# A change to a kernel

A Trainium2 kernel in raw Bass. Each change is traced through the code before it is run; then its result is given, and at the end why.

## The inputs

The reference program's inputs, by name, type and shape:

~~~text
x: float32 [2, 512, 128]
ctx_1024: float32 [2, 77, 128]
mask_1x1xSxS2_ik0: int32 [1, 1, 512, 77]
mask_1x1xSxS2_fk1: float32 [1, 1, 512, 77]
mask_BxS2_bk0: bool [2, 77]
L0_ffn_w_gate: float32 [384, 128]
L0_ffn_w_up: float32 [384, 128]
L0_ffn_w_down: float32 [128, 384]
L1_xattn_Wq: float32 [128, 128]
L1_xattn_bq: float32 [128]
L1_xattn_Wk: float32 [128, 128]
L1_xattn_bk: float32 [128]
L1_xattn_Wv: float32 [128, 128]
L1_xattn_bv: float32 [128]
L1_xattn_Wo: float32 [128, 128]
L1_xattn_bo: float32 [128]
L1_ffn_ln1_weight: float32 [128]
L1_ffn_ln1_bias: float32 [128]
L1_ffn_ln2_weight: float32 [128]
L1_ffn_ln2_bias: float32 [128]
L1_ffn_qkv_weight: float32 [256, 128]
L1_ffn_proj_weight: float32 [128, 128]
L1_ffn_router_weight: float32 [128, 8]
L1_ffn_moe_w1: float32 [8, 128, 512]
L1_ffn_moe_w2: float32 [8, 512, 128]
L2_xattn_Wq: float32 [128, 128]
L2_xattn_bq: float32 [128]
L2_xattn_Wk: float32 [128, 128]
L2_xattn_bk: float32 [128]
L2_xattn_Wv: float32 [128, 128]
L2_xattn_bv: float32 [128]
L2_xattn_Wo: float32 [128, 128]
L2_xattn_bo: float32 [128]
L2_ffn_Wqkv: float32 [6, 128, 3072]
L2_ffn_q_scale: float32 [6, 64]
L2_ffn_k_scale: float32 [6, 64]
L2_ffn_Wo: float32 [6, 1024, 128]
L2_ffn_ln_g: float32 [6, 128]
L2_ffn_ln_b: float32 [6, 128]
L2_ffn_W1: float32 [6, 128, 682]
L2_ffn_b1: float32 [6, 682]
L2_ffn_W2: float32 [6, 341, 128]
L2_ffn_b2: float32 [6, 128]
L3_xattn_g1: float32 [128]
L3_xattn_b1: float32 [128]
L3_xattn_g2: float32 [128]
L3_xattn_b2: float32 [128]
L3_xattn_Wq: float32 [128, 1024]
L3_xattn_Wkv: float32 [128, 2048]
L3_xattn_Wout: float32 [1024, 128]
L3_ffn_gamma: float32 [128]
L3_ffn_beta: float32 [128]
L3_ffn_router_w: float32 [8, 128]
L3_ffn_W1: float32 [8, 128, 512]
L3_ffn_W2: float32 [8, 512, 128]
~~~

## The kernel

This version passes the check below. Parts that the changes do not touch are left out, as marked.

~~~python
from contextlib import ExitStack
import numpy as np
import concourse.bass as bass
from concourse import mybir
F32 = mybir.dt.float32
# ... lines 6 to 11 stand in the diff
X = mybir.AxisListType.X
PARTS = 8
P = 128
B = 2
S = 512
T = B * S
NT = T // P
KC = 77
H = 16
EPS = 1e-5
BIG = 1e30
NEG = -1e30
SEG = 8
SC = S // SEG
STEPS = KC + SEG - 1
ROWS = SEG + KC + SEG
DH = P // H
HK = H * KC
HKC = -(-HK // P)
HKP = HKC * P
HGROUPS = ((0, 6), (6, 6), (12, 4))
E = 8
FF = 512
CAP = -(-T * 2 * 5 // (E * 4))
assert CAP == 320
DEPTH = 6
D2 = 64
WIN = 32
INNER = H * D2
FFI = 341
GUESS = float(0x5f3759df - 2 ** 30 - 2 ** 22)
QW = 384
QMAX = 32767.0
MAGIC = 1.5 * 2.0 ** 23
class Tally:
    def __init__(self):
        self.seen = {}
    def __call__(self, who, sem):
        key = (who, sem.name)
        self.seen[key] = self.seen.get(key, 0) + 1
        return self.seen[key]
def build(nc, io):
    ctx = ExitStack()
    n = Tally()
    def sem(name):
        return ctx.enter_context(nc.semaphore(name))
    def sb(name, shape, dt=F32, at=None):
        return (at or ctx).enter_context(nc.sbuf_tensor(name, shape, dt))
    def dram(name, shape, dt=F32):
        return nc.dram_tensor(name, shape, dt, kind="Internal").ap()
    def view(ap, offset, dims):
        return bass.AP(tensor=ap.tensor, offset=offset, ap=dims)
    PS = ctx.enter_context(nc.psum_tensor("PS", [P, 8, 512], F32))
    x = sb("x", [P, B, S])
    xn = sb("xn", [P, B, S])
    xc = sb("xc", [P, B, S])
    sq = sb("sq", [P, B, S])
    rstd = sb("rstd", [P, 2, NT])
    root = sb("root", [P, 1])
    cst = sb("cst", [P, C_ALL])
    vec = sb("vec", [P, V_ALL])
    row = sb("row", [1, R_ALL])
    ctxT = sb("ctxT", [P, B * KC])
    ctxN = sb("ctxN", [KC, B, P])
    def const(name):
        a, w = C_AT[name]
        return cst[:, a:a + w]
    def column(name):
        a = V_AT[name][0]
        return vec[:, a:a + 1]
    ident = const("ident")
    loaded = sem("loaded")
    x_ready = sem("x_ready")
    vec_step = sem("vec_step")
    LOADS = 2
    context_loaded = sem("context_loaded")
    CONTEXT_LOADS = 4
    table_loaded = sem("table_loaded")
    class Chain:
        def __init__(self, s, who="dve"):
            self.s, self.who = s, who
        def step(self, ins):
            ins.then_inc(self.s, 1)
            self.at = n(self.who, self.s)
        def link(self, eng, ins):
            ins.then_inc(self.s, 1)
            eng.wait_ge(self.s, n(self.who, self.s))
    order = Chain(vec_step)
    class Norm:
        def __init__(self, tag, parts=(0, 1), banks=(6, 7), chain=None):
            self.parts, self.banks, self.chain = parts, banks, chain or order
            self.mean_ready = sem(tag + "_mean_ready")
            self.centred = sem(tag + "_centred")
            self.squared = sem(tag + "_squared")
            self.var_ready = sem(tag + "_var_ready")
            self.std_ready = sem(tag + "_std_ready")
            self.rstd_ready = sem(tag + "_rstd_ready")
            self.spread_ready = sem(tag + "_spread_ready")
            self.normed = sem(tag + "_normed")
            self.uses = {}
        def wait(self, eng, who, halves=2):
            eng.wait_ge(self.normed, 2 * (self.uses[who] - 1) + halves)
        BLOCKS = S // P
        def pe(self, pe, src, src_ready):
            self.uses["pe"] = self.uses.get("pe", 0) + 1
            for b in self.parts:
                if src_ready is not None:
                    pe.wait_ge(src_ready, n("pe", src_ready))
                pe.matmul(PS[:, self.banks[b], :], const("mean"), src[:, b, :], start=True, stop=True)\
                  .then_inc(self.mean_ready, 1)
            for b in self.parts:
                pe.wait_ge(self.squared, n("pe", self.squared))
                for j in range(self.BLOCKS):
                    at = self.BLOCKS * b + j
                    mm = pe.matmul(PS[:, self.banks[self.parts[0]], at:at + 1], sq[:, b, P * j:P * j + P],
                                   const("mean")[:, 0:1], start=True, stop=True)
            mm.then_inc(self.var_ready, 1)
            pe.wait_ge(self.rstd_ready, n("pe", self.rstd_ready))
            for b in self.parts:
                for j in range(self.BLOCKS):
                    at = self.BLOCKS * b + j
                    mm = pe.transpose(PS[:, self.banks[b], P * j:P * j + P],
                                      rstd[:, 1, at:at + 1].broadcast_to([P, P]), ident)
                mm.then_inc(self.spread_ready, 1)
        def act(self, act):
            self.uses["act"] = self.uses.get("act", 0) + 1
            act.activation(root[:, :], const("eps"), ACT.Sqrt)
            for b in self.parts:
                act.wait_ge(self.centred, n("act", self.centred))
                act.activation(sq[:, b, :], xc[:, b, :], ACT.Square).then_inc(self.squared, 1)
            act.wait_ge(self.var_ready, n("act", self.var_ready))
            act.activation(rstd[:, 0, :], PS[:, self.banks[self.parts[0]], 0:B * self.BLOCKS], ACT.Sqrt,
                           bias=const("eps")).then_inc(self.std_ready, 1)
        def dve(self, dve, src, dst, gamma=None, beta=None):
            self.uses["dve"] = self.uses.get("dve", 0) + 1
            c = self.chain
            for b in self.parts:
                dve.wait_ge(self.mean_ready, n("dve", self.mean_ready))
                dve.tensor_tensor(xc[:, b, :], src[:, b, :], PS[:, self.banks[b], :], ALU.subtract)\
                   .then_inc(self.centred, 1)
            dve.wait_ge(self.std_ready, n("dve", self.std_ready))
            dve.reciprocal(rstd[:, 1, :], rstd[:, 0, :]).then_inc(self.rstd_ready, 1)
            for b in self.parts:
                dve.wait_ge(self.spread_ready, n("dve", self.spread_ready))
                if gamma is None:
                    dve.tensor_tensor(dst[:, b, :], xc[:, b, :], PS[:, self.banks[b], :], ALU.mult)\
                       .then_inc(self.normed, 1)
                else:
                    c.link(dve, dve.tensor_tensor(xc[:, b, :], xc[:, b, :], PS[:, self.banks[b], :],
                                                  ALU.mult))
                    dve.tensor_scalar(dst[:, b, :], xc[:, b, :], gamma, beta, ALU.mult, ALU.add)\
                       .then_inc(self.normed, 1)
    norm = Norm("ln")
    class Align:
        OUT = ((0, 56, 0, 49), (56, STEPS, 49, KC))
        PATH = ((64, KC), (40, 64), (0, 40))
        def __init__(self):
            at = self.stack = ExitStack()
            self.aa = sb("al_aa", [KC, B], at=at)
            self.ctxm2 = sb("al_ctxm2", [P, B * KC], at=at)
            self.dist = sb("al_dist", [KC, B, S], at=at)
            self.big = sb("al_big", [KC, B, S + 1], at=at)
            self.skew = sb("al_skew", [32, STEPS, SC], at=at)
            self.hist = sb("al_hist", [32, STEPS + 1, SC + 1], at=at)
            self.low = sb("al_low", [32, SC], at=at)
            self.cur = sb("al_cur", [KC, B, S + 1], at=at)
# ... lines 178 to 184 stand in the diff
            self.c1 = sb("al_c1", [P, B * KC], at=early)
            self.c2 = sb("al_c2", [P, B * KC], at=early)
# ... lines 187 to 194 stand in the diff
            self.costs = dram("al_costs", [B, ROWS, S])
            self.big_set = sem("al_big_set")
            self.aa_ready = sem("al_aa_ready")
            self.xsq = sem("al_xsq")
            self.prod_ready = sem("al_prod_ready")
            self.d2_ready = sem("al_d2_ready")
            self.dist_ready = sem("al_dist_ready")
            self.skew_in = sem("al_skew_in")
            self.scan_done = sem("al_scan_done")
            self.shifted = sem("al_shifted")
            self.ctxm2_ready = sem("al_ctxm2_ready")
            self.costs_out = sem("al_costs_out")
            self.rows_in = sem("al_rows_in")
# ... lines 208 to 214 stand in the diff
            self.cmask_in = sem("al_cmask_in")
            self.cn_ready = sem("al_cn_ready")
        def strip(self, b, k0, k1):
            return view(self.costs, (b * ROWS + 1 + k0) * S + (SEG - 1) * SC,
                        [[S - SC, SEG], [S, k1 - k0], [1, SC]])
        def skew_load(self, eng, b):
            for i in range(SEG):
                j = SEG - 1 - i
                eng.dma_start(self.skew[SEG * b + i:SEG * b + i + 1, j:j + KC, :],
# ... lines 224 to 233 stand in the diff
            self.skew_load(sp, 0)
            attend1.vb_sp(sp)
            for c, (k0, k1, r0, r1) in enumerate(self.OUT):
                sp.wait_ge(self.scan_done, k1 + 1)
                for b in range(B):
                    sp.dma_start(self.strip(b, k0, k1), self.hist[SEG * b:SEG * b + SEG, k0 + 1:k1 + 1, 1:])\
                      .then_inc(self.costs_out, 16)
                sp.wait_ge(self.costs_out, 32 * c + 32)
                for b in range(B):
                    sp.dma_start(self.cur[r0:r1, b, 1:], self.costs[b, SEG + r0:SEG + r1, :]).then_inc(self.rows_in, 16)
                    a, z = max(r0, 1), r1
                    sp.dma_start(self.big[a:z, b, 1:], self.costs[b, SEG + a - 1:SEG + z - 1, :])\
                      .then_inc(self.rows_in, 16)
            sp.wait_ge(self.enter_ready, 1)
            self.path_load(sp, 0)
        def act(self, act):
            act.wait_ge(context_loaded, 16 * CONTEXT_LOADS)
            for b in range(B):
                act.activation(self.dist[:, b, 0:P], ctxN[:, b, :], ACT.Square,
                               accum_out=self.aa[:, b:b + 1]).then_inc(self.aa_ready, 1)
            norm.wait(act, "act")
            for b in range(B):
                act.activation(sq[:, b, :], xn[:, b, :], ACT.Square).then_inc(self.xsq, 1)
            for b in range(B):
                act.wait_ge(self.d2_ready, b + 1)
                act.activation(self.dist[:, b, :], self.t0[:, b, :], ACT.Sqrt).then_inc(self.dist_ready, 1)
            act.wait_ge(self.big_set, 3)
            act.wait_ge(self.dist_ready, 2)
            self.skew_load(act, 1)
# ... lines 263 to 268 stand in the diff
                    pe.wait_ge(self.ctxm2_ready, 1)
                pe.wait_ge(self.xsq, b + 1)
                pe.matmul(PS[0:KC, b, :], const("one")[:, 0:KC], sq[:, b, :], start=True, stop=False)
                pe.matmul(PS[0:KC, b, :], self.ctxm2[:, KC * b:KC * b + KC], xn[:, b, :],
# ... lines 273 to 280 stand in the diff
                  .then_inc(self.sum_ready, 1)
        def ctx_pe(self, pe):
            pe.matmul(PS[:, 6, 0:B * KC], const("mean"), ctxT[:, :], start=True, stop=True).then_inc(norm.mean_ready, 1)
            pe.wait_ge(norm.squared, n("pe", norm.squared))
            pe.matmul(PS[:, 6, 256:256 + B * KC], const("mean"), self.c1[:, :], start=True, stop=True)\
              .then_inc(norm.var_ready, 1)
        def ctx_act(self, act):
            act.wait_ge(norm.var_ready, n("act", norm.var_ready))
            act.activation(self.c2[:, :], PS[:, 6, 256:256 + B * KC], ACT.Sqrt, bias=const("eps"))\
               .then_inc(norm.std_ready, 1)
        def ctx_dve(self, dve):
            dve.wait_ge(norm.mean_ready, n("dve", norm.mean_ready))
            order.link(dve, dve.tensor_tensor(self.c0[:, :], ctxT[:, :], PS[:, 6, 0:B * KC], ALU.subtract))
            dve.tensor_tensor(self.c1[:, :], self.c0[:, :], self.c0[:, :], ALU.mult).then_inc(norm.squared, 1)
        def ctx_out_dve(self, dve):
            dve.wait_ge(norm.std_ready, n("dve", norm.std_ready))
            order.link(dve, dve.reciprocal(self.c2[:, :], self.c2[:, :]))
            order.link(dve, dve.tensor_tensor(self.c0[:, :], self.c0[:, :], self.c2[:, :], ALU.mult))
            dve.tensor_scalar(cn[:, :], self.c0[:, :], column("la_g1"), column("la_b1"), ALU.mult, ALU.add)\
               .then_inc(self.cn_ready, 1)
            dve.wait_ge(self.cmask_in, 32)
            for r in (0, D2):
                one = slice(r, r + 1)
                order.link(dve, dve.tensor_copy(self.mneg[one, :], self.mraw[one, :]))
                order.link(dve, dve.tensor_scalar(self.mneg[one, :], self.mneg[one, :], -NEG, NEG, ALU.mult, ALU.add))
                dve.tensor_copy(mnegb[one, :], self.mneg[one, :])
            dve.tensor_copy(oneb[:, :], const("one")).then_inc(self.cn_ready, 1)
        def cmask_sp(self, sp):
            for r in (0, D2):
                sp.dma_start(self.mraw[r:r + 1, :], io["la_mask"]).then_inc(self.cmask_in, 16)
        def strips_dve(self, dve):
            dve.memset(self.skew[:, :, :], BIG).then_inc(self.big_set, 1)
        def dve(self, dve):
            iota = const("iota")
            dve.wait_ge(context_loaded, 16 * CONTEXT_LOADS)
            dve.tensor_scalar(self.ctxm2[:, :], ctxT[:, :], -2.0, None, ALU.mult).then_inc(self.ctxm2_ready, 1)
            dve.wait_ge(self.aa_ready, 2)
            for b in range(B):
                dve.wait_ge(self.prod_ready, b + 1)
                dve.tensor_scalar(self.t0[:, b, :], PS[0:KC, b, :], self.aa[:, b:b + 1], 0.0, ALU.add, ALU.max)\
                   .then_inc(self.d2_ready, 1)
            a = C_AT["rinit"][0]
            dve.tensor_copy(self.hist[:, 0, :], cst[0:32, a:a + SC + 1]).then_inc(self.scan_done, 1)
            attend1.kv_dve(dve, 3)
            self.ctx_dve(dve)
            attend1.kb_dve(dve)
            dve.wait_ge(self.skew_in, 2 * SEG * 16)
            shift = [p + 1 if p < 16 and p % SEG < SEG - 1 else 31 for p in range(32)]
            for k in range(STEPS):
                now, last = self.hist[:, k + 1, :], self.hist[:, k, :]
                dve.wait_ge(self.scan_done, k + 1)
                dve.stream_shuffle(now[:, 0:1], last[:, SC:SC + 1], shift)
                dve.tensor_tensor(self.low[:, :], last[:, 1:], last[:, 0:SC], ALU.min).then_inc(self.shifted, 1)
                dve.wait_ge(self.shifted, k + 1)
                dve.tensor_tensor_scan(now[:, 1:], self.low[:, :], self.skew[:, k, :], now[:, 0:1],
                                       ALU.min, ALU.add).then_inc(self.scan_done, 1)
            self.ctx_out_dve(dve)
            dve.wait_ge(table_loaded, 16)
            dve.wait_ge(self.rows_in, 64 * len(self.OUT))
            above, diag, left = self.big[:, :, 1:], self.big[:, :, 0:S], self.cur[:, :, 0:S]
            cols = iota[0:KC, :].unsqueeze(1).broadcast_to([KC, B, S])
            order.step(dve.tensor_tensor(self.t1[:, :, :], diag, above, ALU.is_le))
            order.link(dve, dve.tensor_tensor(self.t0[:, :, :], diag, above, ALU.min))
            order.link(dve, dve.tensor_tensor(self.keep[:, :, :], left, self.t0[:, :, :], ALU.is_ge))
            order.link(dve, dve.tensor_tensor(self.t1[:, :, :], cols, self.t1[:, :, :], ALU.subtract))
            for b in range(B):
                order.link(dve, dve.tensor_tensor(self.t1[:, b, :], self.t1[:, b, :], self.keep[:, b, :], ALU.mult))
                dve.tensor_tensor_scan(self.enter[:, b, :], self.t1[:, b, :], self.t1[:, b, :], 0.0,
                                       ALU.max, ALU.max).then_inc(self.enter_ready, 1)
            order.link(dve, dve.tensor_tensor(self.t0[:, :, :], cols, self.keep[:, :, :], ALU.mult))
# ... lines 351 to 370 stand in the diff
                    self.keep[:, b, :], iota[0:KC, :], self.entT[:, b:b + 1], self.left[:, b, :],
                    ALU.is_equal, ALU.mult, accum_out=self.exT[:, b:b + 1]))
                order.link(dve, dve.tensor_scalar(self.t0[:, b, :], iota[0:KC, :], self.entT[:, b:b + 1], None,
                                                  ALU.is_le))
                dve.scalar_tensor_tensor(self.t1[:, b, :], iota[0:KC, :], self.exT[:, b:b + 1], self.t0[:, b, :],
                                         ALU.is_ge, ALU.mult).then_inc(self.on_ready, 1)
            for b in range(B):
                dve.wait_ge(self.sum_ready, b + 1)
                dve.tensor_tensor(x[:, b, :], x[:, b, :], PS[:, b, :], ALU.add).then_inc(x_ready, 1)
    class Quantised:
        QF = 384
        CH = QF // P
        def __init__(self):
            CH = self.CH
            at = self.stack = ExitStack()
            self.wraw = sb("q_wraw", [P, 3, QW], at=at)
            self.wmax = sb("q_wmax", [P, 3, QW // 32], at=at)
            self.winv = sb("q_winv", [P, 3, QW // 32], at=at)
            self.wT = sb("q_wT", [P, 3, CH, P], at=at)
            self.h = sb("q_h", [P, 4, CH, T], at=at)
            self.mx = sb("q_mx", [P, 8], at=at)
            self.sc = sb("q_sc", [P, 8], at=at)
            self.inv = sb("q_inv", [P, 8], at=at)
            self.top = sb("q_top", [1, 8], at=at)
            self.w_in = sem("q_w_in")
            self.w_ready = sem("q_w_ready")
            self.wT_ready = sem("q_wT_ready")
            self.wT_copied = sem("q_wT_copied")
            self.mx_ready = sem("q_mx_ready")
            self.mxT_ready = sem("q_mxT_ready")
            self.top_ready = sem("q_top_ready")
            self.spread = sem("q_spread")
            self.x_quant = sem("q_x_quant")
            self.prod = sem("q_prod")
            self.evac = sem("q_evac")
            self.gate_quant = sem("q_gate_quant")
            self.sig_ready = sem("q_sig_ready")
            self.o_quant = sem("q_o_quant")
            self.down = sem("q_down")
        def sp(self, sp):
            for k, w in enumerate(("wg", "wu", "wd")):
                sp.dma_start(self.wraw[:, k, :], io["q_" + w]).then_inc(self.w_in, 16)
        def weights_dve(self, dve):
            dve.wait_ge(self.w_in, 48)
            blocks = self.wraw[:, :, :].rearrange("p k (g i) -> p (k g) i", i=32)
            G = 3 * QW // 32
            mx, inv = self.wmax[:, :, :].rearrange("p k g -> p (k g)"), self.winv[:, :, :].rearrange("p k g -> p (k g)")
            order.link(dve, dve.tensor_reduce(mx, blocks, X, ALU.max, apply_absolute_value=True))
            order.link(dve, dve.tensor_scalar(mx, mx, 1.0 / 7.0, 1e-12, ALU.mult, ALU.max))
            order.link(dve, dve.reciprocal(inv, mx))
            order.link(dve, dve.tensor_tensor(blocks, blocks, inv.unsqueeze(2).broadcast_to([P, G, 32]), ALU.mult))
            flat = self.wraw[:, :, :].rearrange("p k i -> p (k i)")
            order.link(dve, dve.tensor_scalar(flat, flat, MAGIC, -MAGIC, ALU.add, ALU.add))
            order.link(dve, dve.tensor_scalar(flat, flat, -8.0, 7.0, ALU.max, ALU.min))
            dve.tensor_tensor(blocks, blocks, mx.unsqueeze(2).broadcast_to([P, G, 32]), ALU.mult)\
               .then_inc(self.w_ready, 1)
        def weights_pe(self, pe):
            pe.wait_ge(self.w_ready, 1)
            for k in range(3):
                for c in range(self.CH):
                    mm = pe.transpose(PS[:, 3 + k, P * c:P * c + P], self.wraw[:, k, P * c:P * c + P], ident)
                mm.then_inc(self.wT_ready, 1)
        def weights_act(self, act):
            for k in range(3):
                act.wait_ge(self.wT_ready, k + 1)
                act.activation(self.wT[:, k, :, :].rearrange("p c i -> p (c i)"), PS[:, 3 + k, 0:QW], ACT.Copy)\
                   .then_inc(self.wT_copied, 1)
        def scale_dve(self, dve, j, src):
            dve.tensor_reduce(self.mx[:, j:j + 1], src, X, ALU.max, apply_absolute_value=True)\
               .then_inc(self.mx_ready, 1)
            dve.wait_ge(self.mxT_ready, n("dve", self.mxT_ready))
            dve.tensor_reduce(self.top[:, j:j + 1], PS[0:1, 7, 0:P], X, ALU.max).then_inc(self.top_ready, 1)
            dve.wait_ge(self.spread, n("dve", self.spread))
            order.link(dve, dve.tensor_scalar(self.sc[:, j:j + 1], PS[:, 7, P:P + 1], 1.0 / QMAX, 1e-12,
                                              ALU.mult, ALU.max))
            order.link(dve, dve.reciprocal(self.inv[:, j:j + 1], self.sc[:, j:j + 1]))
        def scale_pe(self, pe, j):
            pe.wait_ge(self.mx_ready, n("pe", self.mx_ready))
            pe.transpose(PS[0:1, 7, 0:P], self.mx[:, j:j + 1], ident).then_inc(self.mxT_ready, 1)
            pe.wait_ge(self.top_ready, n("pe", self.top_ready))
            pe.matmul(PS[:, 7, P:P + 1], const("one")[0:1, :], self.top[:, j:j + 1], start=True, stop=True)\
# ... lines 452 to 503 left out
        def act(self, act):
            k = 0
            for dst in (1, 0):
                for c in range(self.CH):
                    for b in range(B):
                        act.wait_ge(self.prod, k + 1)
                        act.activation(self.h[:, dst, c, S * b:S * b + S], PS[:, k % 6, :], ACT.Copy)\
# ... lines 511 to 514 left out
    class ContextAttention:
# ... lines 516 to 519 left out
        def __init__(self, tag, mask_is_int, use, early):
# ... lines 521 to 524 left out
            self.mraw = sb(name("mraw"), [P, NT // B, KC], I32 if mask_is_int else F32, at=early)
# ... lines 526 to 529 left out
            (self.w_in, self.qo_in, self.mask_ready, self.pads, self.kv_prod, self.kv_ready, self.kb_ready, self.vb_out,
             self.vb_in, self.q_prod, self.q_ready, self.scores, self.scores_read, self.centred, self.exps,
             self.rden_ready, self.probs, self.turned, self.pT_ready, self.mixed, self.o_ready, self.out_prod) = [
                self.sems[what] for what in self.COUNTS]
# ... lines 534 to 544 left out
        def early_sp(self, sp):
# ... lines 546 to 551 left out
            else:
                sp.sem_inc(self.w_in, 16)
# ... lines 554 to 564 left out
        def pe_prepare(self, pe, bank):
# ... lines 566 to 568 left out
            for b in range(B):
                at = 256 + P * b
                pe.matmul(PS[0:KC, bank, at:at + P], ctxT[:, KC * b:KC * b + KC], self.wkv[:, 1, :], start=True, stop=False)
                mm = pe.matmul(PS[0:KC, bank, at:at + P], const("one")[0:1, 0:KC], row[:, a:a + P], start=False, stop=True)
# ... lines 573 to 579 left out
        def kv_act(self, act, bank):
            act.wait_ge(self.kv_prod, self.past["kv_prod"] + 1)
            act.activation(self.v[:, :, :].rearrange("k b f -> k (b f)"), PS[0:KC, bank, 256:256 + B * P], ACT.Copy)\
# ... lines 583 to 585 left out
        def kb_on(self, eng):
            if self.mask_is_int:
                eng.tensor_scalar(cmask[:, :, :], self.mraw[:, :, :], 0, NEG, ALU.is_equal, ALU.mult)\
                   .then_inc(self.mask_ready, 1)
            else:
                eng.tensor_scalar(cmask[:, :, :], self.mraw[:, :, :], -1e9, None, ALU.mult)\
                   .then_inc(self.mask_ready, 1)
            for b in range(B):
                eng.tensor_tensor(kb[:, b, :, :], self.k[:, b, :].unsqueeze(1).broadcast_to([P, H, KC]),
                                  const("hm").unsqueeze(2).broadcast_to([P, H, KC]), ALU.mult)\
# ... lines 596 to 610 left out
        def pe(self, pe):
# ... lines 612 to 618 left out
            for t in range(NT + 2):
                if t < NT:
# ... lines 621 to 625 left out
                    for g, (h0, nh) in enumerate(HGROUPS):
# ... lines 627 to 629 left out
                if t >= 2:
# ... lines 631 to 633 left out
                    for c in range(HKC):
                        if u >= 1 and c % 4 == 0:
                            pe.wait_ge(self.pT_ready, self.past["pT_ready"] + 3 * (u - 1) + c // 4 + 1)
                        mm = pe.transpose(PS[:, 3 + c // 4, P * (c % 4):P * (c % 4) + P],
                                          self.s[:, u % 3, P * c:P * c + P], ident)
# ... lines 639 to 654 left out
        def act(self, act):
# ... lines 656 to 659 left out
            for t in range(NT + 2):
                if t >= 2:
                    u = t - 2
                    b, j = divmod(u, NT // B)
                    for g in range(3):
# ... lines 665 to 668 left out
                        act.activation(self.pT[:, u % 2, c0:c1, :].rearrange("p c f -> p (c f)"),
                                       PS[:, 3 + g, 0:P * (c1 - c0)], ACT.Copy).then_inc(self.pT_ready, 1)
# ... lines 671 to 674 left out
                if t >= 2 and j == NT // B - 1:
                    act.wait_ge(self.mixed, self.past["mixed"] + u + 1)
                    act.activation(self.o[:, b, :], PS[:, 6, :], ACT.Copy).then_inc(self.o_ready, 1)
        def dve(self, dve):
            scale = float(1.0 / np.sqrt(np.float32(DH)))
            dve.wait_ge(self.mask_ready, self.past["mask_ready"] + 1)
            dve.wait_ge(self.pads, self.past["pads"] + 1)
            for t in range(NT + 1):
                if t < NT:
# ... lines 684 to 688 left out
                    for g, (h0, nh) in enumerate(HGROUPS):
                        ins = dve.scalar_tensor_tensor(
# ... lines 691 to 710 left out
    class PairAttention:
        def __init__(self):
# ... lines 713 to 721 left out
            (self.w_in, self.prod, self.q_ready, self.v_ready, self.qk_ready, self.scores, self.s1_ready,
             self.centred, self.exps, self.mixed, self.out_prod, self.h2_ready) = [
                sem("pa_" + what) for what in (
# ... lines 725 to 727 left out
        def pe(self, pe):
# ... lines 729 to 732 left out
            for bank, (w, b) in enumerate(((0, 1), (1, 0), (1, 1), (2, 0), (2, 1))):
# ... lines 734 to 736 left out
            for b in range(B):
                pe.wait_ge(self.qk_ready, b + 1)
                pe.matmul(PS[:, 5 + b, :], const("blk8"), self.qk[:, b, :], start=True, stop=True)\
# ... lines 740 to 745 left out
        def act(self, act):
            norm.act(act)
            act.wait_ge(self.prod, 1)
            act.activation(self.q[:, :], PS[:, 0, :], ACT.Copy).then_inc(self.q_ready, 1)
            for b in range(B):
                act.wait_ge(self.prod, 4 + b)
                act.activation(self.v[:, b, :], PS[:, 3 + b, :], ACT.Copy).then_inc(self.v_ready, 1)
            act.wait_ge(self.scores, 2)
            act.activation(self.s[:, 1, :], PS[:, 6, :], ACT.Copy).then_inc(self.s1_ready, 1)
            act.wait_ge(self.centred, 1)
            act.activation(self.s[:, :, :], self.s[:, :, :], ACT.Exp, scale=float(1.0 / np.sqrt(np.float32(DH))))\
               .then_inc(self.exps, 1)
            norm.act(act)
        def dve(self, dve):
# ... lines 760 to 767 left out
            order.step(dve.tensor_tensor(self.s[:, 0, :], PS[:, 5, :], self.m[:, :], ALU.subtract))
# ... lines 769 to 783 left out
    class Experts:
# ... lines 785 to 788 left out
        def __init__(self, tag, act_fn, temperature, capped, use):
# ... lines 790 to 806 left out
            (self.router_in, self.rank_step, self.logits, self.g_centred, self.g_exps, self.g_ready, self.g_turned,
             self.wT_ready, self.wb_prod, self.wb_ready, self.w_in0, self.w_in1, self.h_prod, self.h_ready,
             self.y_prod, self.y_used, self.y_step) = [self.sems[what] for what in self.COUNTS]
# ... lines 810 to 814 left out
        def sp(self, sp, between=None):
# ... lines 816 to 820 left out
            with sp.Fori(0, E // 2 - 1) as i:
                for slot in range(2):
                    sp.wait_ge(self.y_prod, self.past["y_prod"] + i * 4 + 2 * slot + 4)
                    e = i * 2 + 2 + slot
                    sp.dma_start(self.w1[:, slot, :], io[self.tag + "_w1"][bass.ds(e, 1)].rearrange("a p f -> p (a f)"))\
                      .then_inc(self.w_in[slot], 16)
                    sp.dma_start(self.w2[:, slot, :, :],
                                 io[self.tag + "_w2"][bass.ds(e, 1)].rearrange("a (c p) d -> p (a c) d", p=P))\
# ... lines 829 to 831 left out
        def gate_dve(self, dve):
            logits = PS[:, 6, 0:NT * E].rearrange("p (t e) -> p t e", e=E)
            w, sel, t2, ex = [self.g[:, k, :, :] for k in range(4)]
            r0, r1 = self.r[:, 0, :], self.r[:, 1, :]
            wide = lambda r: r.unsqueeze(2).broadcast_to([P, NT, E])
            kidx = const("kidx").unsqueeze(1).broadcast_to([P, NT, E])
            def pick(src, dst):
                order.link(dve, dve.tensor_reduce(r0, src, X, ALU.max))
                order.link(dve, dve.tensor_tensor(dst, src, wide(r0), ALU.is_equal))
                order.link(dve, dve.tensor_tensor(dst, dst, kidx, ALU.mult))
                order.link(dve, dve.tensor_reduce(r0, dst, X, ALU.max))
                order.link(dve, dve.tensor_tensor(dst, dst, wide(r0), ALU.is_equal))
            dve.wait_ge(self.logits, self.past["logits"] + 1)
            order.link(dve, dve.tensor_reduce(r0, logits, X, ALU.max))
            dve.tensor_tensor(ex, logits, wide(r0), ALU.subtract).then_inc(self.g_centred, 1)
            dve.wait_ge(self.g_exps, self.past["g_exps"] + 1)
            pick(ex, sel)
            order.link(dve, dve.scalar_tensor_tensor(w, sel, -2.0, ex, ALU.mult, ALU.add))
            pick(w, t2)
            order.link(dve, dve.tensor_tensor(sel, sel, t2, ALU.add))
            order.link(dve, dve.tensor_tensor(w, ex, sel, ALU.mult))
            order.link(dve, dve.tensor_reduce(r1, w if self.capped else ex, X, ALU.add))
            order.link(dve, dve.reciprocal(r1, r1))
            dve.tensor_tensor(w, w, wide(r1), ALU.mult).then_inc(self.g_ready, 1)
# ... lines 856 to 867 left out
            for b in range(B):
                dve.wait_ge(self.g_turned, self.past["g_turned"] + 3 + b)
                dve.scalar_tensor_tensor(self.wT[:, S * b:S * b + S], self.rank[:, S * b:S * b + S], float(CAP),
# ... lines 871 to 895 left out
        def turn_pe(self, pe, k):
            for t in range(NT):
                mm = pe.transpose(PS[0:E, 6 + t // 4, P * (t % 4):P * (t % 4) + P], self.g[:, k, t, :], ident)
                if t % 4 == 3:
                    mm.then_inc(self.g_turned, 1)
        def pe(self, pe):
# ... lines 902 to 907 left out
            pe.sem_inc(self.y_prod, 2)
# ... lines 909 to 935 left out
        def spread_act(self, act, u):
            e, b = divmod(u, B)
            act.wait_ge(self.wb_prod, self.past["wb_prod"] + u + 1)
            act.activation(self.wb[:, e, b, :], PS[:, 6 + u % 2, :], ACT.Copy).then_inc(self.wb_ready, 1)
        def act(self, act):
            act.sem_inc(self.h_ready, 4)
# ... lines 942 to 952 left out
        def dve(self, dve, base):
            dve.sem_inc(self.y_used, 2)
# ... lines 955 to 957 left out
            with dve.Fori(0, E // 2) as i:
                for u in range(4):
# ... lines 960 to 962 left out
                    dve.tensor_tensor(self.y[:, u % 2, :], PS[:, 4 + u % 2, :],
                                      self.wb[:, bass.ds(i * 2 + slot, 1), b, :].rearrange("p a s -> p (a s)"),
# ... lines 965 to 968 left out
            dve.sem_inc(x_ready, 2)
    class Stack:
# ... lines 971 to 973 left out
        def __init__(self):
# ... lines 975 to 1012 left out
            (self.c_in, self.w_in, self.wf_in, self.qks_in, self.set_up, self.rot_ready,
# ... lines 1014 to 1019 left out
             self.down_added, self.scaled) = [
                sem("st_" + what) for what in (
# ... lines 1022 to 1041 left out
        def load_f(self, sp, l):
            one = lambda name: io[name][l:l + 1]
            sp.dma_start(self.wo[:, l % 2, :, :], one("st_wo").rearrange("a (c p) d -> p (a c) d", p=P))\
              .then_inc(self.wf_in, 16)
            sp.dma_start(self.w1[:, l % 2, :], one("st_w1").rearrange("a p n -> p (a n)")).then_inc(self.wf_in, 16)
            sp.dma_start(self.w2[:, l % 2, 0:2, :], one("st_w2")[:, 0:256, :].rearrange("a (c p) d -> p (a c) d", p=P))\
              .then_inc(self.wf_in, 16)
            sp.dma_start(self.w2[0:FFI - 256, l % 2, 2, :], one("st_w2")[:, 256:, :].rearrange("a p d -> p (a d)"))\
              .then_inc(self.wf_in, 16)
            sp.dma_start(self.sv[:, l % 2, :], one("st_sv").rearrange("a p n -> p (a n)")).then_inc(self.wf_in, 16)
        W = 3 * 16
        WF = 5 * 16
        def v_load(self, sp, T, e, h, first, count, to, signal):
            rows = slice(64 * e + WIN * h, 64 * e + WIN * h + WIN)
            src = view(self.v_out, ((T % 4) * P + WIN * first) * INNER + 512 * e,
                       [[INNER, WIN], [WIN * INNER, count], [1, 512]])
            sp.dma_start(self.vv[rows, to:to + count, e, :], src).then_inc(self.vshift[signal], 16)
# ... lines 1059 to 1114 left out
        def act_proj(self, act, T, m):
# ... lines 1116 to 1118 left out
            if m < 2:
                if m == 0 and T >= 2:
                    act.wait_ge(self.v_stored, T * 16 - 16)
                act.activation(self.v[:, t % 2, 512 * m:512 * m + 512], ps, ACT.Copy).then_inc(self.v_evac, 1)
# ... lines 1123 to 1129 left out
        def dve_proj(self, dve, T, c):
# ... lines 1131 to 1154 left out
            if c == 3:
# ... lines 1156 to 1159 left out
                dve.tensor_scalar(y.bitcast(I32), ss.bitcast(I32), -0.5, GUESS, ALU.mult, ALU.add)\
                   .then_inc(self.guess, 1)
        def dve_tables(self, dve, l):
# ... lines 1163 to 1165 left out
            for k in range(2):
                for j in range(2):
                    ins = dve.tensor_tensor(self.rot[:, k, j, :, :], self.base[:, k, j, :, :],
# ... lines 1169 to 1171 left out
        def pool_proj(self, pool, T):
# ... lines 1173 to 1180 left out
            for _ in range(3):
                for f in (lambda: pool.tensor_tensor(g, y, y, ALU.mult),
                          lambda: pool.tensor_tensor(g, g, ss, ALU.mult),
                          lambda: pool.tensor_tensor(g, g, const("threehalves").broadcast_to([P, 32]), ALU.add),
# ... lines 1185 to 1193 left out
        def pe_turn_r(self, pe, T, g):
# ... lines 1195 to 1199 left out
            for j in range(4):
                mm = pe.transpose(PS[:, 4 + g % 2, P * j:P * j + P], self.r[:, T % 2, g, P * j:P * j + P], ident)
            mm.then_inc(self.r_turned, 1)
        def act_turn_r(self, act, T, g):
# ... lines 1204 to 1208 left out
            act.activation(dst, src, ACT.Copy).then_inc(self.r_evac, 1)
# ... lines 1210 to 1249 left out
        def pe_turn_p(self, pe, T, half):
# ... lines 1251 to 1255 left out
            for j in range(4):
                mm = pe.transpose(PS[:, 4 + half, P * j:P * j + P],
                                  self.e[:, 4 * half + j, :, :].rearrange("p e k -> p (e k)"), ident)
            mm.then_inc(self.p_turned, 1)
        def act_turn_p(self, act, T, half):
# ... lines 1261 to 1263 left out
            act.activation(self.pT[:, 4 * half:4 * half + 4, :], PS[:, 4 + half, :].rearrange("p (c n) -> p c n", c=4),
                           ACT.Copy).then_inc(self.p_evac, 1)
        def pe_mix(self, pe, T):
# ... lines 1267 to 1269 left out
            for c in range(8):
                for w in range(4):
                    g = slice(WIN * w, WIN * w + WIN)
# ... lines 1273 to 1285 left out
        def pe_turn_o(self, pe, T, half):
# ... lines 1287 to 1291 left out
            for j in range(4):
                c = 4 * half + j
                mm = pe.transpose(PS[:, 4 + half, P * j:P * j + P], self.on[:, c, :, :].rearrange("p e d -> p (e d)"),
                                  ident)
            mm.then_inc(self.o_turned, 1)
        def act_turn_o(self, act, T, half):
# ... lines 1298 to 1300 left out
            act.activation(self.oT[:, 4 * half:4 * half + 4, :], PS[:, 4 + half, :].rearrange("p (c n) -> p c n", c=4),
                           ACT.Copy).then_inc(self.o_evac, 1)
# ... lines 1303 to 1326 left out
        def pe_centre(self, pe, u):
# ... lines 1328 to 1330 left out
            pe.matmul(PS[:, 6, :], const("centre"), self.xf[:, :], start=True, stop=True).then_inc(self.centred, 1)
        def act_ln_square(self, act, u):
# ... lines 1333 to 1337 left out
            act.activation(xc[:, 0, :], PS[:, 6, :], ACT.Copy, scale=self.sv[:, l % 2, 0:1]).then_inc(self.scaled, 1)
        def pe_var(self, pe, u):
            pe.wait_ge(self.lnsq, u + 1)
            for j in range(self.TILES):
                mm = pe.matmul(PS[:, 7, j:j + 1], sq[:, 0, P * j:P * j + P], const("mean")[:, 0:1],
                               start=True, stop=True)
            mm.then_inc(self.var, 1)
        def act_table(self, act, function):
            k = (ACT.Exp, ACT.Sqrt, ACT.Gelu).index(function)
            act.activation(self.table[:, k:k + 1], const("eps"), function)
        def act_ln_root(self, act, u):
            act.wait_ge(self.var, u + 1)
            act.activation(self.rs[:, 0, :], PS[:, 7, 0:self.TILES], ACT.Sqrt, bias=const("eps")).then_inc(self.std, 1)
# ... lines 1351 to 1353 left out
        def pe_spread(self, pe, u):
            pe.wait_ge(self.rstd, u + 1)
            for j in range(self.TILES):
                mm = pe.transpose(PS[:, 7, P * j:P * j + P], self.rs[:, 1, j:j + 1].broadcast_to([P, P]), ident)
# ... lines 1358 to 1391 left out
        def pe_down(self, pe, u):
            l = u // B
            pe.wait_ge(self.act_ready, 3 * u + 3)
            for j, (a, w) in enumerate(self.CHUNKS):
# ... lines 1396 to 1548 left out
        def pool(self, pool):
            for k, what in enumerate((self.xs[64:P, :, 0:1], self.xf[64:P, 0:1], self.kT[:, :, 0:WIN],
                                      self.vv[:, 0:4, :, :], self.vv[:, 4:8, :, :])):
                pool.memset(what, 0.0).then_inc(self.set_up, 1)
# ... lines 1553 to 1555 left out
    class LatentAttention:
# ... lines 1557 to 1564 left out
        def __init__(self):
# ... lines 1566 to 1584 left out
            self.wc_in, self.pT_other = [sem("la_" + what) for what in ("wc_in", "pT_other")]
        def c(self, what, k):
            return self.WAS.get(what, 0) + k
# ... lines 1588 to 1633 left out
        def act_piece(self, act, i, k):
            act.wait_ge(self.proj, self.c("proj", self.PIECES * i + k + 1))
            dst, src, scale = self.piece(i, k)
            act.activation(dst, src, ACT.Copy, scale=scale).then_inc(self.act_took, 1)
# ... lines 1638 to 1641 left out
        def pe_scores(self, pe, v):
# ... lines 1643 to 1650 left out
            rows = [slice(D2 * e, D2 * e + D2) for e in range(2)]
# ... lines 1652 to 1660 left out
            for e in (1, 0):
                one = slice(D2 * e, D2 * e + 1)
                pe.matmul(span[e][:, S:], oneb[one, :], mnegb[one, KC * b:KC * b + KC],
                          start=False, stop=True, skip_group_check=True).then_inc(self.scores, 1)
        def pe_turn(self, pe, v):
# ... lines 1666 to 1672 left out
            for e in (1, 0):
                for k in range(4):
                    mm = pe.transpose(PS[:, 4 + 3 * e, P * k:P * k + P], self.p[:, v % 2, e, P * k:P * k + P], ident)
                if e:
                    mm.then_inc(self.turned, 1)
                mm = pe.transpose(PS[0:KC, 5, P * e:P * e + P], self.p[:, v % 2, e, S:], ident)
            mm.then_inc(self.turned, 1)
        def pe_sums(self, pe, g):
# ... lines 1681 to 1683 left out
            for k in range(2):
                for e in range(2):
                    u = (2 * g + k) % 4
                    pe.matmul(PS[64 * e:64 * e + 64, 6, 256 + P * k:256 + P * k + P],
                              self.rden[:, u, e:e + 1].broadcast_to([P, D2]), ident, start=True, stop=True,
# ... lines 1689 to 1750 left out
        def act(self, act):
            for k in self.ACT_PIECES:
                self.act_piece(act, 0, k)
            for v in range(self.STEPS + 3):
# ... lines 1755 to 1757 left out
                if v < self.STEPS:
                    for e in (1, 0):
                        act.wait_ge(self.maxed, self.c("maxed", 2 * v + 2 - e))
                        act.activation(self.p[:, v % 2, e, :], self.span(e), ACT.Exp, bias=self.nmx[:, v % 4, e:e + 1],
                                       accum_out=self.den[:, v % 4, e:e + 1]).then_inc(self.exps, 1)
# ... lines 1763 to 1766 left out
        def act_turned(self, act, u):
# ... lines 1768 to 1771 left out
            act.activation(self.pT[:, g % 2, 1, 0:4, at:at + P], PS[:, 7, :].rearrange("p (k q) -> p k q", k=4),
                           ACT.Copy).then_inc(self.pT_other, 1)
        def act_sums(self, act, g):
            act.wait_ge(self.mixed, self.c("mixed", g + 1))
            act.activation(self.sums[:, g % 2, :], PS[:, 6, 256:512], ACT.Copy).then_inc(self.sums_ready, 1)
# ... lines 1777 to 1842 left out
    def _(sp):
# ... lines 1844 to 1848 left out
        sp.dma_start(row[:, :], io["row"]).then_inc(context_loaded, 16)
        attend1.early_sp(sp)
        align.cmask_sp(sp)
        sp.dma_start(cst[:, C_FIRST:], io["cst"][:, C_FIRST:]).then_inc(table_loaded, 16)
# ... lines 1853 to 1963 left out
    at, out = 0, {}
# ... lines 1965 to 1968 left out
C_AT, C_ALL = spans([("ident", P), ("mean", P), ("one", P), ("slide", 31), ("eps", 1), ("rinit", SC + 1),
                     ("hm", H), ("kidx", E), ("threehalves", 1), ("iota", S), ("blk8", P), ("centre", P)])
C_FIRST = C_AT["iota"][0]
# ... lines 1972 to 1978 left out
R_AT, R_ALL = spans([("l1_bv", P), ("l2_bv", P)])
def constants():
    c = np.zeros((P, C_ALL), np.float32)
    def put(name, a):
        at, w = C_AT[name]
        c[:, at:at + w] = a
    put("ident", np.eye(P))
    put("mean", 1.0 / P)
    put("one", 1.0)
# ... lines 1988 to 1993 left out
    put("iota", np.arange(S)[None])
# ... lines 1995 to 2015 left out
def lay(inputs):
# ... lines 2017 to 2025 left out
    a["row"] = np.concatenate([f("L1_xattn_bv"), f("L2_xattn_bv")])[None]
# ... lines 2027 to 2054 left out
def kernel(**inputs):
# ... lines 2056 to 2059 left out
    io = {k: nc.dram_tensor("in_" + k, a.shape, mybir.dt.from_np(a.dtype), kind="ExternalInput").ap()
          for k, a in arrays.items()}
    io["out"] = nc.dram_tensor("out_x", (P, B, S), F32, kind="ExternalOutput").ap()
# ... lines 2063 to 2066 left out
~~~

## The check

Each version is built for the chip and then run in the instruction-level simulator with its race detector on. The run must end, and the outputs must be finite and agree with the reference within bounds. A version can fail by a data race, a semaphore race, a deadlock, NaN or inf, wrong values, a read of memory that it has not written, or a refusal by the build. The simulator fills memory that was never written with NaN and refuses most reads of bytes that still belong to an earlier tile. The race detector takes semaphore waits and drains, with what follows from them, as order. Queue order serves between TensorE's matmuls and transposes, except in the row-tile case below; on another engine it does not order a compute instruction's write after an earlier compute instruction's read, whatever the distance. It also counts as data races, when nothing orders them, two engines on one PSUM bank and 32-partition quadrant, reads included; two matmuls from different row tiles of one tiling mode into one bank and quadrant; and two Pool instructions in which different Q7 cores both read or both write the same 16 partitions, the cores being counted from each operand's start partition. A wait on an engine's compute instruction covers its earlier compute instructions. Most reads of SBUF or PSUM bytes last written under another tensor's name are refused, padding included.

## Change 1, to the kernel above

~~~diff
--- before.py
+++ after.py
@@ -6,6 +6,7 @@
 F16 = mybir.dt.float16
 BF16 = mybir.dt.bfloat16
 I32 = mybir.dt.int32
+I16 = mybir.dt.int16
 U8 = mybir.dt.uint8
 ALU = mybir.AluOpType
 ACT = mybir.ActivationFunctionType
@@ -178,7 +179,7 @@
             self.t0 = sb("al_t0", [KC, B, S], at=at)
             self.t1 = sb("al_t1", [KC, B, S], at=at)
             self.keep = sb("al_keep", [KC, B, S], at=at)
-            self.enter = sb("al_enter", [KC, B, S], F16, at=at)
+            self.enter = sb("al_enter", [KC, B, S], I16, at=at)
             self.left = sb("al_left", [KC, B, S], at=at)
             early = ExitStack()
             self.c0 = sb("al_c0", [P, B * KC], at=early)
@@ -187,8 +188,8 @@
             self.mraw = sb("al_mraw", [D2 + 1, B * KC], U8, at=early)
             self.mneg = sb("al_mneg", [D2 + 1, B * KC], at=early)
             early.close()
-            self.path = sb("al_path", [B, KC, S], F16, at=at)
-            self.ent = sb("al_ent", [B, KC], at=at)
+            self.path = sb("al_path", [33, KC, S], I16, at=at)
+            self.ent = sb("al_ent", [33, KC], at=at)
             self.entT = sb("al_entT", [KC, B], at=at)
             self.exT = sb("al_exT", [KC, B], at=at)
             self.pick = sb("al_pick", [B, 2, S], at=at)
@@ -208,7 +209,6 @@
             self.enter_ready = sem("al_enter_ready")
             self.path_in = [sem("al_path_in%d" % k) for k in range(len(self.PATH))]
             self.walked = sem("al_walked")
-            self.ent_ready = sem("al_ent_ready")
             self.entT_ready = sem("al_entT_ready")
             self.on_ready = sem("al_on_ready")
             self.sum_ready = sem("al_sum_ready")
@@ -224,10 +224,25 @@
                               self.dist[:, b, SC * j:SC * j + SC]).then_inc(self.skew_in, 16)
         def path_load(self, eng, b):
             for k, (r0, r1) in enumerate(self.PATH):
-                eng.dma_start(self.path[b:b + 1, r0:r1, :], self.enter[r0:r1, b, :]).then_inc(self.path_in[k], 16)
+                eng.dma_start(self.path[32 * b:32 * b + 1, r0:r1, :], self.enter[r0:r1, b, :]).then_inc(self.path_in[k], 16)
+        def walk(self, eng, b, copy):
+            one = slice(32 * b, 32 * b + 1)
+            iota = const("iota")
+            landed = {r1 - 1: k for k, (r0, r1) in enumerate(self.PATH)}
+            at = S - 1
+            for row in range(KC - 1, 0, -1):
+                if row in landed:
+                    eng.wait_ge(self.path_in[landed[row]], 32)
+                at = eng.value_load(self.path[one, row, bass.ds(at, 1)], min_val=0, max_val=S - 1)
+                step = copy(self.ent[one, row - 1:row], iota[one, bass.ds(at, 1)])
+            step.then_inc(self.walked, 1)
         def pool(self, pool):
             pool.memset(self.big[:, :, :], BIG).then_inc(self.big_set, 1)
             pool.memset(self.cur[:, :, 0:1], BIG).then_inc(self.big_set, 1)
+            pool.memset(self.ent[:, :], float(S - 1)).then_inc(self.walked, 1)
+            pool.wait_ge(self.walked, 1)
+            pool.wait_ge(table_loaded, 16)
+            self.walk(pool, 0, pool.tensor_copy)
         def sp(self, sp):
             sp.wait_ge(self.big_set, 3)
             sp.wait_ge(self.dist_ready, 1)
@@ -263,6 +278,9 @@
             self.ctx_act(act)
             act.wait_ge(self.enter_ready, 2)
             self.path_load(act, 1)
+            act.wait_ge(table_loaded, 16)
+            act.wait_ge(self.walked, 1)
+            self.walk(act, 1, lambda to, what: act.activation(to, what, ACT.Copy))
         def pe(self, pe):
             for b in range(B):
                 if b == 0:
@@ -273,8 +291,8 @@
                           start=False, stop=True).then_inc(self.prod_ready, 1)
             attend1.pe_prepare(pe, 3)
             self.ctx_pe(pe)
-            pe.wait_ge(self.ent_ready, 1)
-            pe.transpose(PS[0:KC, 2, 0:B], self.ent[:, :], ident[0:B, 0:B]).then_inc(self.entT_ready, 1)
+            pe.wait_ge(self.walked, 3)
+            pe.transpose(PS[0:KC, 2, 0:33], self.ent[:, :], ident[0:33, 0:33]).then_inc(self.entT_ready, 1)
             for b in range(B):
                 pe.wait_ge(self.on_ready, b + 1)
                 pe.matmul(PS[:, b, :], ctxN[:, b, :], self.t1[:, b, :], start=True, stop=True)\
@@ -351,20 +369,8 @@
             for b in range(B):
                 order.step(dve.tensor_tensor_scan(self.left[:, b, :], self.t0[:, b, :], self.t0[:, b, :], 0.0,
                                                   ALU.max, ALU.max))
-            dve.memset(self.ent[:, KC - 1:KC], float(S - 1)).then_inc(self.walked, 1)
-            landed = {r1 - 1: k for k, (r0, r1) in enumerate(self.PATH)}
-            for k in range(KC - 1):
-                at = KC - 1 - k
-                if at in landed:
-                    dve.wait_ge(self.path_in[landed[at]], 32)
-                dve.wait_ge(self.walked, k + 1)
-                dve.scalar_tensor_tensor(self.pick[:, k % 2, :], iota[0:B, :], self.ent[:, at:at + 1],
-                                         self.path[:, at, :], ALU.is_equal, ALU.mult,
-                                         accum_out=self.ent[:, at - 1:at]).then_inc(self.walked, 1)
-            dve.wait_ge(self.walked, KC)
-            dve.sem_inc(self.ent_ready, 1)
             dve.wait_ge(self.entT_ready, 1)
-            order.link(dve, dve.tensor_copy(self.entT[:, :], PS[0:KC, 2, 0:B]))
+            order.link(dve, dve.tensor_copy(self.entT[:, :], PS[0:KC, 2, 0:33:32]))
             dve.wait_ge(order.s, order.at)
             for b in range(B):
                 order.step(dve.scalar_tensor_tensor(
~~~

### Trace

1. The hunks, in diff order.
   - `I16` is a new dtype name.
   - `enter` changes from F16 to I16, with shape [77, 2, 512] kept.
   - `path` changes from [2, 77, 512] F16 to [33, 77, 512] I16, and `ent` from [2, 77] to [33, 77].
   - Semaphore `ent_ready` goes.
   - `path_load` targets partition `32 * b`, and a new `walk` uses `value_load` and a copy.
   - `pool` gains a memset of `ent`, two waits and walk 0. `act` gains two waits and walk 1.
   - `pe` waits `walked` 3 and transposes 33 rows into bank 2, columns 0:33.
   - The DVE walk is removed, and the copy to `entT` reads columns `0:33:32`.

2. Space and aliasing. `path` took 77·512·2 = 78848 bytes per partition and still does; `ent` is still 308. Sizes per partition do not depend on the partition count, so offsets do not move. `path` comes after `early.close()`, so it may lie over `c0`, `c1`, `c2`, `mraw` and `mneg`, about 2.6 KB and inside `path`'s 78 KB. Is partition 32 of those bytes, used by `c0` to `c2`, free when the DMA writes it? The DMAs follow `sp.wait_ge(self.enter_ready, 1)` and `act.wait_ge(self.enter_ready, 2)`. These increments come from DVE scans placed after `self.ctx_out_dve(dve)`, the last reader of `c0` and `c2`. PE's read of `c1` precedes `var_ready`, then `std_ready`, which DVE awaited. Both partitions are ordered.

3. The early memset of `ent`. It now runs at Pool's start instead of late on DVE. `ent` follows `path`, at an offset 78848 bytes past the early scratch, so those small tensors do not reach it. Other stacks are in left-out lines; `big`, from the same stack, is already written at that point of the Pool stream.

4. Values of `enter` in int16. Its data are `cols - (diag <= above)` times `keep`, whole numbers from -1 to 511, scanned by max from 0.0. The result lies in 0..511, exact in int16, and within `min_val=0, max_val=S - 1`. Source and destination of the DMA are both I16, so no cast is asked of the hardware DGE, which the Trainium skill reserves to SWDGE.

5. The walk by hand. `landed` is {76: 0, 63: 1, 39: 2}.
   - First trip: row 76 waits `path_in[0]` for 32, loads `path[76, 511]`, and writes `ent[75] = iota[at]`.
   - Row 63 waits `path_in[1]`; its range 40..63 has landed whole.
   - Row 39 waits `path_in[2]`, covering 0..39.
   - Last trip: row 1 writes `ent[0]` and increments.

   The old step gave `ent[at-1] = path[at, ent[at]]` by a masked sum; this is the same recurrence. Column 76 keeps 511 from the memset. Each `path_in` gets 16 from SP's DMA and 16 from ACT's, so 32 means both landed completely.

6. Does either copy read an unloaded constant? `iota` lies from `C_FIRST`, loaded by the DMA that increments `table_loaded` by 16. Pool and ACT both wait 16. `cst` spans all partitions, so row 32 exists. ACT uses Copy, which the Trainium skill lists as filler in every activation table set.

7. `walked` by count. The memset gives 1. Pool's last copy and ACT's last copy each give 1, and both lie behind a wait for 1. So value 1 can only come from the memset, and PE's 3 needs all three. ACT writes partition 32 after the memset, and Pool writes partition 0 after its own wait. Only the last copy of each walk increments, but a wait on an engine's compute instruction covers its earlier compute instructions. No ambiguous increment remains.

8. Q7 cores: the memset starts at partition 0 and the Pool copy is partition 0 to 0, so the same core serves the same partitions. Successive copies write distinct columns and read only `iota`. No crossing of cores.

9. Could Pool or ACT, now blocked in the walk, hold up something the scan needs? ACT's aligned work, with `skew_load(act, 1)` and `ctx_act`, precedes the walk. Pool's `big_set` increments precede it too. The first attention's `kb_dve` and `kv_dve` are named on DVE inside `align.dve`. What Pool runs after `align.pool` is left out; printed waits of DVE on `mask_ready` and `pads` are in the attention's own `dve`, after alignment. No printed cycle forms.

10. PE: `ent` is [33, 77], fully written under its own name by the memset, so rows 1..31 are 511 and finite. The identity is 33×33 and the output [77, 33], all fp32. The output takes 132 bytes of bank 2. DVE between `enter_ready` and `entT_ready` runs only SBUF operations (`t0`, `left`), so bank 2 is not shared at that time by a printed access. Columns 0 and 32 fill `entT[:, 0:2]`, and `0:33:32` yields two elements.

11. The removed DVE waits: did they order anything else? `t1` is read by the enter scans; the later `order.link` on `t0 = cols * keep` waits for an instruction behind them. That link also closes the read of `keep`. `left`'s scans use `order.step`; the link after `entT` and `dve.wait_ge(order.s, order.at)` cover them before `t0` is rewritten. The `walked` waits went together with their only increments, and `ent_ready` has no printed user left.

12. The register form. Is a two-byte `value_load` legal on Pool and ACT, and do 76 loads per engine fit the registers? The operand is one element at `bass.ds(at, 1)`, whose address is a multiple of 2, meeting the element alignment rule in the Trainium skill. That skill does not say which dtypes a register load takes, nor the register count. Each new `at` replaces the former and only the next load and one copy use it, so few values are live. This stays open towards a refusal by the build.

13. An int16 result of `tensor_tensor_scan`: the old output was F16, already narrower than fp32, and the destination is SBUF, so the PSUM write-width rule does not bear on it. Vector arithmetic is fp32 inside, and the integers are far below 2^24.

14. Weighing. No race, wrong value or deadlock was followed to an end on the printed lines. The remaining doubt is step 12, a build refusal over register loads, then unseen Pool work behind the walk. The riskiest new access is `value_load` from `path[one, row, bass.ds(at, 1)]`, whose data are closed by `eng.wait_ge(self.path_in[landed[row]], 32)`. The forecast is that the version passes.

Verdict before the run: it passes the check (chance of passing: 70 in 100).

### Result

The version passed the check. It also gave the right result on a Trainium2 chip.

## Why change 1 passed

A near version was refused by the build:

~~~text
AssertionError: TensorSave output 0 (al_entI) accesses 1 partitions starting at partition 75; an SBUF/PSUM operand of a non-DMA instruction must start at partition 0 (up to 128 partitions), 64 (up to 64) or 32 or 96 (up to 32)
  line 1825, in build: @block.sync
  line 1836, in _: align.sp(sp)
  line 247, in sp: self.walk(sp, 0)
  line 225, in walk: eng.store(self.entI[k - 1:k, b:b + 1], at)
~~~

From that version to this one (the hunks that bear on the fault; 5 others are left out):

~~~diff
--- before.py
+++ after.py
@@ -178,5 +180,5 @@
             self.t1 = sb("al_t1", [KC, B, S], at=at)
             self.keep = sb("al_keep", [KC, B, S], at=at)
-            self.enter = sb("al_enter", [KC, B, S], I32, at=at)
+            self.enter = sb("al_enter", [KC, B, S], I16, at=at)
             self.left = sb("al_left", [KC, B, S], at=at)
             early = ExitStack()
@@ -205,5 +208,7 @@
             self.rows_in = sem("al_rows_in")
             self.enter_ready = sem("al_enter_ready")
+            self.path_in = [sem("al_path_in%d" % k) for k in range(len(self.PATH))]
             self.walked = sem("al_walked")
+            self.entT_ready = sem("al_entT_ready")
             self.on_ready = sem("al_on_ready")
             self.sum_ready = sem("al_sum_ready")
@@ -245,5 +260,6 @@
                     sp.dma_start(self.big[a:z, b, 1:], self.costs[b, SEG + a - 1:SEG + z - 1, :])\
                       .then_inc(self.rows_in, 16)
-            self.walk(sp, 0)
+            sp.wait_ge(self.enter_ready, 1)
+            self.path_load(sp, 0)
         def act(self, act):
             act.wait_ge(context_loaded, 16 * CONTEXT_LOADS)
@@ -272,4 +292,6 @@
             attend1.pe_prepare(pe, 3)
             self.ctx_pe(pe)
+            pe.wait_ge(self.walked, 3)
+            pe.transpose(PS[0:KC, 2, 0:33], self.ent[:, :], ident[0:33, 0:33]).then_inc(self.entT_ready, 1)
             for b in range(B):
                 pe.wait_ge(self.on_ready, b + 1)
@@ -348,6 +370,7 @@
                 order.step(dve.tensor_tensor_scan(self.left[:, b, :], self.t0[:, b, :], self.t0[:, b, :], 0.0,
                                                   ALU.max, ALU.max))
-            dve.wait_ge(self.walked, 3)
-            order.link(dve, dve.tensor_copy(self.entT[:, :], self.entI[:, :]))
+            dve.wait_ge(self.entT_ready, 1)
+            order.link(dve, dve.tensor_copy(self.entT[:, :], PS[0:KC, 2, 0:33:32]))
+            dve.wait_ge(order.s, order.at)
             for b in range(B):
                 order.step(dve.scalar_tensor_tensor(
~~~

The easiest place to break was where the register-driven walk puts its operands. Each trip loads one element of `path` and writes one element of `ent`, so a row index on the partition axis would start instructions at arbitrary partitions. `path_load` prevents this: `self.path[32 * b:32 * b + 1, r0:r1, :]` lays all 77 rows of a batch along one partition, 0 or 32, and `walk` uses `one = slice(32 * b, 32 * b + 1)` with the row as a free index.

The near version kept the rows on partitions. `eng.store(self.entI[k - 1:k, b:b + 1], at)` with k = 76 starts at partition 75. The message refuses that: a non-DMA operand must start at 0, 64, 32 or 96. This rule comes from the message. The DMA that reads `self.enter[r0:r1, b, :]` from partition 40 falls outside it, being a DMA.

The data are ordered by `eng.wait_ge(self.path_in[landed[row]], 32)`: two DMAs of 16 per piece. `ent` is whole through the memset and `pe.wait_ge(self.walked, 3)`. The transpose puts partitions 0 and 32 of `ent`, batches 0 and 1, in the columns that `0:33:32` picks.

The trace in hindsight. Steps 4, 5, 7 and 10 carried the forecast: value range, recurrence, semaphore counts, and the filled rows of `ent`. The start-partition rule was never tested; step 6 only says "row 32 exists".

Step 10's "DVE between `enter_ready` and `entT_ready` runs only SBUF operations" holds on the printed lines: the copy that reads PSUM comes after the wait on `entT_ready`. 

Steps 3 and 9 rested partly on left-out lines. The pass settles step 12's doubt for this build: the two-byte load and 76 trips per engine were accepted, and the chip run gave the right result.

To carry over. To carry over: when a per-row walk is moved to register-indexed instructions, check that each compute or store operand starts at partition 0, 32, 64 or 96, with the varying index on the free axis.
